# A change to a kernel

A Trainium2 kernel in raw Bass. Each change is traced through the code before it is run; then its result is given, and at the end why.

## The inputs

The reference program's inputs, by name, type and shape:

~~~text
x: float32 [16, 100, 256]
ctx_768: float32 [16, 361, 192]
mask_BxS2_bk0: bool [16, 361]
g_xattn: float32 [4]
g_ffn: float32 [4]
L0_xattn_ln_x_g: float32 [192]
L0_xattn_ln_x_b: float32 [192]
L0_xattn_ln_l_g: float32 [256]
L0_xattn_ln_l_b: float32 [256]
L0_xattn_qn_g: float32 [64]
L0_xattn_kn_g: float32 [64]
L0_xattn_Wq: float32 [256, 256]
L0_xattn_Wkv: float32 [512, 192]
L0_xattn_Wlkv: float32 [512, 256]
L0_xattn_Wo: float32 [256, 256]
L0_xattn_bo: float32 [256]
L0_ffn_router_w: float32 [256, 8]
L0_ffn_router_b: float32 [8]
L0_ffn_w1: float32 [8, 256, 2048]
L0_ffn_b1: float32 [8, 2048]
L0_ffn_w2: float32 [8, 1024, 256]
L0_ffn_b2: float32 [8, 256]
L1_xattn_Wq: float32 [256, 512]
L1_xattn_Wk: float32 [192, 512]
L1_xattn_Wv: float32 [192, 512]
L1_xattn_Wo: float32 [512, 256]
L1_xattn_bo: float32 [256]
L1_ffn_Ws1: float32 [256, 128]
L1_ffn_Ws2: float32 [128, 256]
L1_ffn_W1: float32 [8, 256, 128]
L1_ffn_W2: float32 [8, 128, 256]
L1_ffn_Wr: float32 [256, 8]
L2_xattn_Wq: float32 [256, 256]
L2_xattn_Wk: float32 [256, 192]
L2_xattn_Wv: float32 [256, 192]
L2_xattn_Wo: float32 [256, 256]
L2_xattn_bo: float32 [256]
L2_ffn_gate_w: float32 [8, 256]
L2_ffn_weight: float32 [8, 256, 256]
L3_xattn_ln1_g: float32 [256]
L3_xattn_ln1_b: float32 [256]
L3_xattn_ln2_g: float32 [192]
L3_xattn_ln2_b: float32 [192]
L3_xattn_Wq: float32 [256, 256]
L3_xattn_bq: float32 [256]
L3_xattn_Wk: float32 [192, 256]
L3_xattn_bk: float32 [256]
L3_xattn_Wv: float32 [192, 256]
L3_xattn_bv: float32 [256]
L3_xattn_Wo: float32 [256, 256]
L3_xattn_bo: float32 [256]
L3_ffn_slot_init: float32 [64, 256]
L3_ffn_w1: float32 [512, 128]
L3_ffn_b1: float32 [128]
L3_ffn_w2: float32 [128, 64]
L3_ffn_b2: float32 [64]
L3_ffn_tau: float32 [1]
L3_ffn_Wih: float32 [768, 256]
L3_ffn_Whh: float32 [768, 256]
L3_ffn_bih: float32 [768]
L3_ffn_bhh: float32 [768]
L3_ffn_wq: float32 [256, 64]
L3_ffn_bq: float32 [64]
L3_ffn_wk: float32 [256, 64]
L3_ffn_bk: float32 [64]
L3_ffn_wv: float32 [256, 256]
L3_ffn_bv: float32 [256]
L3_ffn_ln_g: float32 [256]
L3_ffn_ln_b: float32 [256]
L3_ffn_wvp: float32 [256, 256]
L3_ffn_bvp: float32 [256]
L3_ffn_wo: float32 [256, 256]
L3_ffn_bo: float32 [256]
~~~

## The kernel

This version passes the check below. Parts that the changes do not touch are left out, as marked.

~~~python
from contextlib import ExitStack
import concourse.bass as bass
from concourse import mybir
ALU = mybir.AluOpType
ACT = mybir.ActivationFunctionType
F32 = mybir.dt.float32
U8 = mybir.dt.uint8
U32 = mybir.dt.uint32
I32 = mybir.dt.int32
AXX = mybir.AxisListType.X
B, T, D = 16, 100, 256
NC, DC = 361, 192
P = 128
# ... lines 14 to 18 left out
LN_EPS = 1e-5
# ... lines 20 to 24 left out
PAIRS = (2, 4, 2, 0)
# ... lines 26 to 32 left out
STEPS = tuple(len(e) + sum(len(g) for g in gs) for e, gs in zip(EARLY, GROUPS))
NORMS = (2, 1, 1, 2)
MAXES = (2, 1, 1, 1)
E0, HID0 = 8, 1024
TILES0 = (B * T - E0) // P + E0
# ... lines 38 to 43 left out
ALONE = tuple(n for n in AHEAD if n < 8)
BY_STEP = {5: 0, 6: 1, 3: 4, 4: 3, 7: 2}
# ... lines 46 to 52 stand in the diff
SLOT_ROUNDS = B // (2 * SLOTS_AT_ONCE)
PICKED = 2 * B // SLOT_ROUNDS + 3
NTOK = B * T
TILES = -(-NTOK // P)
GROUP = 4 * T
# ... lines 58 to 78 left out
        self.sem, self.before = sem, before
# ... lines 80 to 87 left out
    counts.update(ctx_in0=16 * B, ctx_in1=16 * B, mask_in0=8 * B * (L == 0), mask_in1=8 * B * (L == 0), cleared=1)
# ... lines 89 to 105 left out
def wait_for(eng, signal, count):
    if isinstance(count, int) and count <= 0:
        return
    eng.wait_ge(signal.sem, signal.before + count)
def apart(eng):
    eng.nop(nofuse=True)
def wait_count(eng, sem, count):
    if isinstance(count, int) and count <= 0:
        return
    eng.wait_ge(sem, count)
def pipelined(eng, prepare, attend, finish, n=B):
    prepare(0, 0)
    attend(0, 0, True)
    attend(1, 1, True)
    with eng.Fori(1, n // 2 - 1) as i:
        attend(2 * i, 0, True)
        attend(2 * i + 1, 1, True)
    attend(n - 2, 0, True)
    attend(n - 1, 1, False)
    finish(n - 1, 1)
# ... lines 126 to 134 left out
def in_turn(eng, one, n=B):
    one(0, 0)
    one(1, 1)
    with eng.Fori(1, n // 2) as i:
        one(2 * i, 0)
        one(2 * i + 1, 1)
def flamingo_kernel(nc, a, out):
    ctx = ExitStack()
    with ctx:
        def sb(name, shape, dt=F32):
            return ctx.enter_context(nc.sbuf_tensor(name, shape, dt))
        def ps(name, shape):
            return ctx.enter_context(nc.psum_tensor(name, shape, F32))
        X = sb("X", [P, B, D])
        ident = sb("ident", [P, P])
        gates = sb("gates", [P, 8])
        x_st6 = sb("x_st6", [P, B, 6])
        neg_half = sb("neg_half", [P, 32])
        work = sb("work", [P, WORK])
        bank = [ps(f"bank{i}", [P, 512]) for i in range(8)]
# ... lines 155 to 157 left out
            def take(self, *shape, dt=F32):
                n = 1
                for s in shape:
                    n *= s
                words = n if dt in (F32, U32, I32) else (n + 3) // 4
                v = work[:, self.at:self.at + words]
                self.at += words
                assert self.at <= WORK, self.at
                if dt != F32:
                    v = v.bitcast(dt)[:, 0:n]
                names = " ".join("abcd"[:len(shape)])
                sizes = {"abcd"[i]: s for i, s in enumerate(shape)}
                return v.rearrange(f"p ({names}) -> p {names}", **sizes)
        loads = []
# ... lines 172 to 219 left out
        ew0 = resident(1, "F0_router_w", 2)
        eb0 = row(1, "F0_router_b")
# ... lines 222 to 229 left out
        loaded = [ctx.enter_context(nc.semaphore(f"weights_loaded_{p}")) for p in range(8)]
        n_loads = [0] * 8
# ... lines 232 to 236 left out
        at = []
        for L in range(4):
            before = {n: sum(raised_by_attention(k)[n] for k in range(L)) for n in raised_by_attention(0)}
            at.append(Named(**{n: Signal(sem, before[n]) for n, sem in shared.by_name.items()}))
        mx0 = signals(nc, ctx, "routed", "ln_x rstd_x x_turned x_copied logits route "
# ... lines 242 to 251 left out
        area = Area()
# ... lines 253 to 257 left out
        XN = [area.take(D) for _ in range(2)]
# ... lines 259 to 264 left out
        OT = area.take(4, T)
# ... lines 266 to 279 left out
        KT, V = zip(*[(area.take(2048), area.take(2048)) for _ in range(2)])
# ... lines 281 to 287 left out
        R_bank = bank[5]
        J_bank = (bank[6], bank[7])
        area = Area()
        Fmv, Frs = area.take(B, 2), area.take(B)
        normed = area.at
        FX = [area.take(D) for _ in range(2)]
        FXT = [area.take(2, T) for _ in range(2)]
        LG = [area.take(8) for _ in range(2)]
        V8 = [area.take(8) for _ in range(2)]
        I8 = [area.take(8, dt=U32) for _ in range(2)]
# ... lines 298 to 301 left out
        mixture = area.at
        TXI = area.take(TILES0, dt=I32)
# ... lines 304 to 311 stand in the diff
        NT = [area.take(E0) for _ in range(4)]
        TE = area.take(TILES0, E0)
# ... lines 314 to 316 left out
        area.at = ct_end
# ... lines 318 to 326 left out
        area.at = kv_at
        W1 = [area.take(2, 2 * HID0) for _ in range(2)]
# ... lines 329 to 334 stand in the diff
        GLG, GV8, GI8 = area.take(TILES, 8), area.take(TILES, 8), area.take(TILES, 8, dt=U32)
# ... lines 336 to 340 left out
        area.at = mixture
# ... lines 342 to 350 left out
        area.at = pairs_at
        def pair_buffers(k):
            w = Named(AL=area.take(2, NS), ALP=ALP[k], ALT=area.take(T), AS=area.take(2), AR=area.take(2), DEN=area.take(1),
                      AX=area.take(1), AU=area.take(1), AI=area.take(1), y6=area.take(6), ymv=area.take(2), yrs=area.take(1))
            at, more = area.at, w.by_name
# ... lines 356 to 386 left out
        for dst, n in ((SI, "slot_init2"), (Sb1, "b1"), (Sbq, "bq"), (Sbk, "bk"), (Sg, "ln_g"), (Sb, "ln_b"), (BD, "apart"),
                       (SW2, "w2")):
            slot_loads.append((dst, a["F3_" + n]))
        for dst, n in ((SIT, "slot_initT2"), (SW1, "w1"), (SWih, "WihT"), (SWhh, "WhhT"), (SWq, "wq"), (SWk, "wk"),
                       (SWv, "wv"), (SWvp, "wvp"), (SWo, "wo")):
            slot_loads.append((dst, a["F3_" + n].rearrange("(c p) n -> p c n", p=P)))
        for dst, n in ((Sbih, "bih"), (Sbhh, "bhh"), (Sb2, "b2"), (Sbv, "bv"), (Sbvp, "bvp"), (Sbo, "bo"), (TAU[:, 0:1], "tau")):
# ... lines 394 to 403 left out
        def begin(eng, p):
            if p > 0:
                eng.wait_ge(ended, 4 * p)
# ... lines 407 to 412 left out
        def _(sp):
            sp.dma_start(gates[:, :], a["gates"].rearrange("(o n) -> o n", o=1).broadcast_to([P, 8])).then_inc(start.gates, 16)
            sp.dma_start(ident[:, :], a["ident"]).then_inc(start.consts, 16)
            def first_loads():
                sp.dma_start(X[0:T, :, :], a["x"].rearrange("b t d -> t b d")).then_inc(start.x_loaded, 16)
                for q, dst, src in loads:
                    if q == 0:
                        sp.dma_start(dst, src, allow_slow_non_contiguous=True).then_inc(loaded[q], 16)
            def later_loads():
                sp.wait_ge(start.zeros, 2)
# ... lines 423 to 429 stand in the diff
                    sp.dma_start(dst, src).then_inc(mx3.w_in, 16)
            def store(i, j):
                s = mx0
                sp.wait_ge(s.y_copied, i + 1)
                apart(sp)
                sp.dma_start(sorted_y[bass.ds(i * P, P), :], YR[j][:, :]
# ... lines 436 to 439 left out
            def attention(L):
# ... lines 441 to 445 left out
                def load(t, j):
# ... lines 447 to 462 left out
                    else:
                        wait_for(sp, s.proj, STEPS[L] * (t - 1))
                        apart(sp)
# ... lines 466 to 472 left out
                if L == 1:
# ... lines 474 to 479 stand in the diff
                    load(2 * i, 0)
# ... lines 481 to 483 left out
            def routed_experts():
                begin(sp, 1)
                s = mx0
                sp.wait_ge(s.places, PLACED)
                def rows(i, j):
                    sp.dma_start(TR[j][:, :], sorted_x[bass.ds(i * P, P), :]).then_inc((s.rows_in0, s.rows_in1)[j], 16)
# ... lines 490 to 541 left out
            begin(sp, PHASES)
            for p in range(PHASES):
                if n_loads[p]:
                    sp.wait_ge(loaded[p], 16 * n_loads[p])
            sp.dma_start(out.rearrange("b t d -> t b d"), X[0:T, :, :]).then_inc(stored, 16)
            sp.wait_ge(stored, 16)
        @block.gpsimd
        def _(pool):
            nc.gpsimd.memset(zeros[:, :], 0.0).then_inc(start.zeros, 1)
# ... lines 551 to 556 stand in the diff
                                                 bass.IndirectOffsetOnAxis(PI[0:T, t:t + 1], 0)
                                                 ).then_inc((mx0.gathered0, mx0.gathered1, mx0.gathered2, mx0.gathered3)[group], 16)
            def attention(L):
                s = at[L]
                if L != 1:
                    begin(pool, 2 * L)
                def norms(t, j):
                    if L in (0, 3):
                        wait_for(pool, s.ln_ctx, 10 * t + 7)
# ... lines 566 to 571 stand in the diff
                def rms(t, j):
                    for n, step in enumerate(RMS_STEPS):
                        k = BY_STEP[step]
                        wait_for(pool, s.qk_rms, 10 * t + 2 * n + 2)
                        nc.gpsimd.tensor_tensor(rr[j][:, 4 * k:4 * k + 4], rr[j][:, 4 * k:4 * k + 4], neg_half[:, 0:4],
                                                ALU.pow).then_inc(s.rqk.sem, 1)
                        v = QK[j][:, k, :].rearrange("p (h w) -> p h w", w=HWID[0])
                        r = rr[j][:, 4 * k:4 * k + 4].rearrange("p (n o) -> p n o", o=1).broadcast_to([P, 4, HWID[0]])
                        wait_for(pool, s.rqk, 5 * t + n + 1)
                        nc.gpsimd.tensor_tensor(v, v, r, ALU.mult).then_inc(s.qk_scaled.sem, 1)
# ... lines 582 to 587 stand in the diff
                    rows_back(0)
                    rows_back(1)
# ... lines 590 to 604 left out
            def rstd_x(s, p, last=True):
                begin(pool, p)
                pool.wait_ge(s.ln_x, B + 1)
                nc.gpsimd.tensor_tensor(Frs[0:T, :], Frs[0:T, :], neg_half[0:T, 0:B], ALU.pow).then_inc(s.rstd_x, 1)
                if last:
# ... lines 610 to 616 stand in the diff
                    nc.gpsimd.indirect_dma_start(sorted_x, bass.IndirectOffsetOnAxis(PI[0:T, t:t + 1], 0), XR0[0:T, t, :],
                                                 None).then_inc(s.scattered, 16)
# ... lines 619 to 622 left out
            def add_rows(s):
                for b in range(B):
                    for i in range(b * T // P, ((b + 1) * T - 1) // P + 1):
                        pool.wait_ge((s.moved0, s.moved1)[i % 2], moved_by(i))
                    nc.gpsimd.tensor_tensor(X[0:T, b, :], X[0:T, b, :], YB[0:T, b, :], ALU.add).then_inc(s.resid, 1)
# ... lines 628 to 634 left out
            def slot_mixer():
# ... lines 636 to 638 left out
                pool.wait_ge(s.ln_x, 2 * B + 1)
# ... lines 640 to 656 left out
        def _(act):
            act.wait_ge(start.gates, 16)
            nc.scalar.activation(gates[:, :], gates[:, :], ACT.Tanh).then_inc(start.gates_done, 1)
            act.wait_ge(loaded[0], 16 * n_loads[0])
            nc.scalar.mul(qg0s[:, :], q_gain[:, :], HWID[0] ** -0.5).then_inc(start.scaled, 1)
            act.wait_ge(start.scaled, 1)
            def attention(L):
# ... lines 664 to 741 left out
                def o_copy(t, j):
                    wait_for(act, s.o_turned, t + 1)
                    wait_for(act, s.out, t)
                    if L == 3:
                        for c in range(2):
                            m = CW[c]
# ... lines 748 to 753 stand in the diff
                                       ).then_inc(s.o_copied.sem, 1)
                def v_copy(t, j):
                    wait_for(act, s.valued, t + 1)
                    for m in range(2):
                        ins = nc.scalar.activation(OT[:, 2 + m, :], R_bank[:, m * T:(m + 1) * T], ACT.Identity,
                                                   bias=bv3[:, m:m + 1])
                    ins.then_inc(s.v_copied.sem, 1)
                def prepare(t, j):
                    for n in steps_of(L, t):
                        step(t, j, n)
                def attend(t, j, more):
                    started = not (isinstance(t, int) and t == 0)
                    if L == 3:
                        if started:
                            o_copy(t - 1, 1 - j)
                        if more:
                            step(t + 1, 1 - j, 0)
                        exp(t, j, 0)
                        if started:
                            v_copy(t - 1, 1 - j)
                    else:
                        exp(t, j, 0)
                        exp(t, j, 1)
                        if started:
                            o_copy(t - 1, 1 - j)
                    for n in EARLY[L]:
                        if more and not (L == 3 and n == 0):
                            step(t + 1, 1 - j, n)
                    if PAIRS[L] == 0:
                        for h in range(H):
                            for n in GROUPS[L][h]:
                                if more:
                                    step(t + 1, 1 - j, n)
                            if h + 2 < H:
                                exp(t, j, h + 2)
                    for p in range(PAIRS[L]):
                        if p + 1 < PAIRS[L]:
                            exp(t, j, 2 * p + 2)
                            exp(t, j, 2 * p + 3)
                        for n in GROUPS[L][p]:
                            if more:
                                step(t + 1, 1 - j, n)
# ... lines 796 to 821 left out
                        step(1 if n < 8 else 0, 1 if n < 8 else 0, n)
                    three_deep(act, first_attend, finish)
# ... lines 824 to 833 stand in the diff
                               bank[u % 2][:, 0:4 * T].rearrange("p (m c t) -> p m c t", m=2, c=2)).then_inc(s.x_copied, 1)
            def exp_difference(s, n, lo, hi):
                act.wait_ge(s.route, n)
# ... lines 837 to 845 stand in the diff
                                   ).then_inc(s.rows_copied, 1)
                def tile(i, j, more):
                    for f in range(HID0 // P):
# ... lines 849 to 853 left out
                        if f == 4 and more:
# ... lines 855 to 972 left out
        def _(dve):
# ... lines 974 to 979 stand in the diff
                nc.vector.scalar_tensor_tensor(X[0:T, lo:hi, :], XR0[0:T, lo:hi, :], gates[0:T, 4:5], X[0:T, lo:hi, :],
                                               ALU.mult, ALU.add).then_inc(mx0.resid, 1)
                dve.wait_ge(mx0.resid, group + 1)
            def attention(L):
                s = at[L]
                H, W, NK, CH = HEADS[L], HWID[L], KEYS[L], CHUNKS[L]
                if L != 1:
                    begin(dve, 2 * L)
# ... lines 988 to 1006 left out
                if L > 0:
                    dve.wait_ge(loaded[2 * L], 16 * n_loads[2 * L])
                def ln_ctx_stats(t, j):
                    wait_for(dve, (s.ctx_in0, s.ctx_in1)[j], 32 * (t // 2 + 1))
                    b = 10 * t
                    for c in range(NCH):
                        nc.vector.bn_stats(st6[j][:, c, :], C[j][:, c, :]).then_inc(s.ln_ctx.sem, 1)
                    wait_for(dve, s.ln_ctx, b + 3)
                    apart(dve)
                    for c in range(NCH):
                        nc.vector.bn_aggr(mv[j][:, c, :], st6[j][:, c, :]).then_inc(s.ln_ctx.sem, 1)
                    wait_for(dve, s.ln_ctx, b + 6)
                    nc.vector.tensor_scalar(rs[j][:, 0:3], mv[j][:, 0:3, 1], LN_EPS, None, ALU.add).then_inc(s.ln_ctx.sem, 1)
                def ln_ctx_norm(t, j):
                    wait_for(dve, s.rstd_ctx, t + 1)
                    for c in range(NCH):
                        nc.vector.tensor_scalar(CNorm[j][:, c, :], C[j][:, c, :], mv[j][:, c, 0:1], rs[j][:, c:c + 1],
                                                ALU.subtract, ALU.mult).then_inc(s.ln_ctx.sem, 1)
                def ln_x(t, j, k):
                    b = 4 * (NORMS[L] * t + k)
                    src = X[0:T, bass.ds(t, 1), :] if k == 0 else XN[j][0:T, :]
                    if L == 0 and k == 0 and isinstance(t, int) and t == 0:
                        x_in()
                        dve.wait_ge(loaded[0], 16 * n_loads[0])
# ... lines 1031 to 1038 left out
                def ln_x_norm(t, j, k):
                    src = X[0:T, bass.ds(t, 1), :] if k == 0 else XN[j][0:T, :]
                    dst = XN[j] if k == 0 else XN2[j]
                    wait_for(dve, s.rstd_x, NORMS[L] * t + k + 1)
                    nc.vector.tensor_scalar(dst[0:T, :], src, mv[j][0:T, 3, 0:1], rs[j][0:T, 3:4],
                                            ALU.subtract, ALU.mult).then_inc(s.ln_x.sem, 1)
# ... lines 1045 to 1059 left out
                def maximum(t, j, h):
# ... lines 1061 to 1063 left out
                    if L == 0:
# ... lines 1065 to 1072 left out
                        nc.vector.tensor_scalar(nmax[k][0:T, :], pmax[k][0:T, :], -1.0, None, ALU.mult).then_inc(s.maxed.sem, 1)
# ... lines 1074 to 1083 left out
                def o_scale(t, j):
# ... lines 1085 to 1088 left out
                    if H == 1:
                        nc.vector.tensor_scalar(O[0:T, 0:DC], O_bank[0:T, 0:DC], rinv[0:T, 0:1], None, ALU.mult
                                                ).then_inc(s.o_scaled.sem, 1)
                    else:
                        nc.vector.tensor_tensor(O[0:T, 0:H * W].rearrange("p (h w) -> p h w", h=H),
                                                O_bank[0:T, 0:H * W].rearrange("p (h w) -> p h w", h=H),
# ... lines 1095 to 1109 stand in the diff
                    ln_x(t, j, 0)
                    if L == 0 or (L == 3 and isinstance(t, int) and t == 0):
                        ln_ctx_norm(t, j)
                    ln_x_norm(t, j, 0)
                    if NORMS[L] == 2:
                        ln_x(t, j, 1)
                        ln_x_norm(t, j, 1)
                def prepare(t, j):
                    if L == 1:
                        add_back(0)
                    norms(0, 0)
                    norms(1, 1)
                    if L == 1:
                        add_back(1)
                def attend(t, j, more):
                    two_more = two_follow(t, more)
                    back = L == 1 and isinstance(t, int) and t == 0
                    maximum(t, j, 0)
                    if H > 1:
                        maximum(t, j, 1)
                    if L == 3 and more:
                        wait_for(dve, s.pv, t)
                        ln_ctx_norm(t + 1, 1 - j)
                    if two_more:
                        norms(t + 2, j)
                    started = not (isinstance(t, int) and t == 0)
                    if PAIRS[L] == 0:
                        for h in range(H):
                            probs_copy(t, j, h)
                            if h + 2 < H:
                                maximum(t, j, h + 2)
                            if h == 0 and started:
                                residual(t - 1, 1 - j)
                    for p in range(PAIRS[L]):
                        probs_copy(t, j, 2 * p)
                        probs_copy(t, j, 2 * p + 1)
                        if p + 1 < PAIRS[L]:
                            maximum(t, j, 2 * p + 2)
                            maximum(t, j, 2 * p + 3)
                        if p == 0 and started:
                            residual(t - 1, 1 - j)
                        if p in (1, 2) and back:
                            add_back(p + 1)
                    o_scale(t, j)
                def first_attend(t, q):
# ... lines 1155 to 1166 left out
                    if not (isinstance(t, int) and t == 0):
                        residual(t - 1, 1 - j)
                    if follows(t, 3):
                        ln_x_norm(t + 3, 1 - j, 0)
                        ln_x(t + 3, 1 - j, 1)
                    if follows(t, 2):
                        rms(t + 2, j, 0)
                        rms(t + 2, j, 1)
# ... lines 1175 to 1182 stand in the diff
                        mask_row(t + 2, j)
                        rms(t + 2, j, 4)
                    o_scale(t, j)
                if L == 0:
# ... lines 1187 to 1191 left out
                        rms(0, 0, n)
                    wait_for(dve, s.proj, order_of(0, 2) + 1)
# ... lines 1194 to 1199 stand in the diff
                end(dve)
            def x_stats(s, L):
                wait_for(dve, at[L].x_stats, B)
                for t in range(B):
                    nc.vector.bn_aggr(Fmv[0:T, t, :], x_st6[0:T, t, :]).then_inc(s.ln_x, 1)
# ... lines 1205 to 1215 stand in the diff
                                        ALU.subtract, ALU.mult).then_inc(s.ln_x, 1)
            def choose(s, n, lo, hi):
                m = hi - lo
                dve.wait_ge(s.logits, hi)
# ... lines 1220 to 1226 left out
                nc.vector.tensor_tensor(GED[:, 0, lo:hi], GV8[:, lo:hi, 1], GV8[:, lo:hi, 0], ALU.subtract).then_inc(s.route, 1)
                for i in range(lo, hi):
                    nc.vector.max_index(GI8[:, i, :], GV8[:, i, :], GLG[:, i, :]).then_inc(s.route, 1)
# ... lines 1230 to 1243 left out
            def weighted(out, w, lo, hi):
                m = hi - lo
                return nc.vector.tensor_tensor(out[:, lo:hi, :], out[:, lo:hi, :],
# ... lines 1247 to 1283 stand in the diff
                for k, d in enumerate((1, 2, 4, 8)):
                    src, dst = CUM[k % 2], CUM[1 - k % 2]
                    dve.wait_ge(s.places, n)
                    nc.vector.tensor_copy(dst[:, 0:d, :], src[:, 0:d, :]).then_inc(s.places, 1)
                    nc.vector.tensor_tensor(dst[:, d:B, :], src[:, d:B, :], src[:, 0:B - d, :], ALU.add).then_inc(s.places, 1)
                    n += 2
                dve.wait_ge(s.places, 9)
                nc.vector.tensor_tensor(GT[:, :, :], wide(CUM[0][:, B - 1:B, :].rearrange("p o e -> p e o"), (E0, STEPS0)),
                                        wide(tile_starts[:, :].rearrange("p (o k) -> p o k", o=1), (E0, STEPS0)),
# ... lines 1293 to 1296 left out
                for k, d in enumerate((1, 2, 4)):
                    src, dst = NT[k], NT[k + 1]
                    dve.wait_ge(s.places, n)
                    nc.vector.tensor_copy(dst[:, 0:d], src[:, 0:d]).then_inc(s.places, 1)
                    nc.vector.tensor_tensor(dst[:, d:E0], src[:, d:E0], src[:, 0:E0 - d], ALU.add).then_inc(s.places, 1)
# ... lines 1302 to 1306 left out
                nc.vector.tensor_tensor(NT[1][:, :], NT[3][:, :], NT[0][:, :], ALU.subtract).then_inc(s.places, 1)
                nc.vector.tensor_tensor(CUM[1][:, :, :], CUM[0][:, :, :], bank[3][:, 0:B * E0].rearrange("p (b e) -> p b e", b=B),
                                        ALU.subtract).then_inc(s.places, 1)
                dve.wait_ge(s.places, 20)
                nc.vector.reduce_sum(TX[0][:, :], TE[:, :, :], axis=AXX).then_inc(s.places, 1)
                nc.vector.tensor_scalar(NT[2][:, :], NT[1][:, :], float(P), None, ALU.mult).then_inc(s.places, 1)
                nc.vector.tensor_tensor(PLACE[0:T, :, :], CUM[1][0:T, :, :],
                                        bank[2][0:T, 0:B * E0].rearrange("p (b e) -> p b e", b=B), ALU.add).then_inc(s.places, 1)
                dve.wait_ge(s.places, 23)
                nc.vector.tensor_scalar(TX[1][:, :], TX[0][:, :], float(E0 - 1), None, ALU.min).then_inc(s.places, 1)
# ... lines 1317 to 1321 left out
                nc.vector.tensor_tensor(PLACE[0:T, :, :], PLACE[0:T, :, :], OH[0:T, :, :], ALU.mult).then_inc(s.places, 1)
# ... lines 1323 to 1325 left out
                dve.wait_ge(s.xr_copied, B)
# ... lines 1327 to 1430 left out
            def slot_mixer():
# ... lines 1432 to 1551 left out
                def y_stats(u, k):
# ... lines 1553 to 1555 left out
                    nc.vector.scalar_tensor_tensor(w.Y[:, :], bank[2 * k + 1][:, 0:D], w.AI[:, 0:1], w.S[:, :],
                                                   ALU.mult, ALU.add).then_inc(s.y_stats, 1)
                    dve.wait_ge(s.y_stats, 4 * u + 1)
                    nc.vector.bn_stats(w.y6[:, :], w.Y[:, :]).then_inc(s.y_stats, 1)
                    dve.wait_ge(s.y_stats, 4 * u + 2)
                    apart(dve)
                    nc.vector.bn_aggr(w.ymv[:, :], w.y6[:, :]).then_inc(s.y_stats, 1)
                    dve.wait_ge(s.y_stats, 4 * u + 3)
                    nc.vector.tensor_scalar(w.yrs[:, :], w.ymv[:, 1:2], LN_EPS, None, ALU.add).then_inc(s.y_stats, 1)
# ... lines 1565 to 1573 left out
                def residual(u, k):
                    dve.wait_ge(s.out, u + 1)
                    dve.wait_ge(s.bo_added, u + 1)
                    xt = X[0:T, 2 * u:2 * u + 2, :]
                    nc.vector.scalar_tensor_tensor(xt, bank[2 * k][0:T, :].rearrange("p (m d) -> p m d", m=2), gates[0:T, 7:8], xt,
                                                   ALU.mult, ALU.add).then_inc(s.resid, 1)
# ... lines 1580 to 1595 left out
                else:
                    (routed_experts, squared_experts, linear_experts, slot_mixer)[p // 2]()
# ... lines 1598 to 1603 stand in the diff
                VN = 512 if L == 1 else 256
                MQ = 4 if L == 1 else 2
                if L != 1:
                    begin(pe, 2 * L)
                wait_for(pe, s.cleared, 1)
                pe.wait_ge(loaded[2 * L], 16 * n_loads[2 * L])
                def step(t, q, n):
                    j = q % 2
                    if L == 0:
                        dst = J_bank[parity_of(t, j, n)]
                        wait_for(pe, s.copied, order_of(t, n) - 1)
                    else:
                        place = place_of(L, t, n)
                        dst = J_bank[(j * STEPS[L] + place) % 2]
# ... lines 1618 to 1628 left out
                    def x_turn():
                        wait_for(pe, s.ln_x, 4 * NORMS[L] * (t + 1))
                        src = XN2[j] if NORMS[L] == 2 else XN[j]
                        for c in range(2):
                            ins = tr(dst[:, c * T:(c + 1) * T], src[0:T, c * P:(c + 1) * P], ident[0:T, 0:T])
                        return ins
# ... lines 1635 to 1740 left out
                def o_turn(t, j):
                    wait_for(pe, s.o_scaled, 2 * (t + 1))
                    wait_for(pe, s.resid, 2 * t)
# ... lines 1744 to 1749 stand in the diff
                    for m in range(2):
                        for c in range(2):
                            ins = nc.tensor.matmul(R_bank[:, m * T:(m + 1) * T], wv[3][0:CW[c], c, m * P:(m + 1) * P],
                                                   OT[0:CW[c], c, :], start=(c == 0), stop=(c == 1))
                    ins.then_inc(s.valued.sem, 1)
                def project(t, j):
                    if L == 3:
                        wait_for(pe, s.v_copied, t + 1)
                    else:
                        wait_for(pe, s.o_copied, t + 1)
                    M = H * W // P
# ... lines 1761 to 1766 stand in the diff
                        step(t, j, n)
                def attend(t, j, more):
                    started = not (isinstance(t, int) and t == 0)
                    scores(t, j, 0)
                    if H > 1:
                        scores(t, j, 1)
                    if started:
                        o_turn(t - 1, 1 - j)
                    for n in EARLY[L]:
                        if more:
                            step(t + 1, 1 - j, n)
                        if L == 3 and n == 0 and started:
                            value(t - 1, 1 - j)
                    if L == 3 and started:
                        project(t - 1, 1 - j)
                    if PAIRS[L] == 0:
                        probs_turn(t, j, 0)
                        for h in range(H):
                            if h + 2 < H:
                                scores(t, j, h + 2)
                            if h == 0 and L != 3 and started:
                                project(t - 1, 1 - j)
                            if h + 1 < H:
                                probs_turn(t, j, h + 1)
                            for n in GROUPS[L][h]:
                                if more:
                                    step(t + 1, 1 - j, n)
                            weigh(t, j, h)
                    for p in range(PAIRS[L]):
                        probs_turn(t, j, 2 * p)
                        probs_turn(t, j, 2 * p + 1)
                        if p == 0 and started:
                            project(t - 1, 1 - j)
                        if p + 1 < PAIRS[L]:
                            scores(t, j, 2 * p + 2)
                            scores(t, j, 2 * p + 3)
                        for n in GROUPS[L][p]:
                            if more:
                                step(t + 1, 1 - j, n)
                        weigh(t, j, 2 * p)
                        weigh(t, j, 2 * p + 1)
# ... lines 1808 to 1842 left out
                if L == 0:
                    for n in ALONE:
# ... lines 1845 to 1878 stand in the diff
                pe.wait_ge(s.places, PLACED)
                def rows_turn(i, j):
                    pe.wait_ge((s.rows_in0, s.rows_in1)[j], 16 * (i // 2 + 1))
                    wait_count(pe, s.rows_copied, i)
                    for c in range(2):
                        ins = nc.tensor.transpose(bank[0][:, c * P:(c + 1) * P], TR[j][:, c * P:(c + 1) * P], ident[:, :])
                    ins.then_inc(s.rows_turned, 1)
                def tile(i, j, more):
# ... lines 1887 to 1911 left out
            def pair_turn(s, u):
                wait_count(pe, s.x_copied, u - 1)
                for m in range(2):
                    pe.wait_ge(s.ln_x, B + 1 + 2 * u + m + 1)
# ... lines 1916 to 1918 left out
                ins.then_inc(s.x_turned, 1)
            def turned(i):
                return -(-(i * P + tile_rows(i)) // (2 * T))
            def tile_logits(s, w, i):
                pe.wait_ge(s.x_copied, turned(i))
# ... lines 1924 to 1927 left out
                ins.then_inc(s.logits, 1)
            def squared_experts():
# ... lines 1930 to 1942 left out
                def down(i):
                    k = tile_rows(i)
                    for c in range(1 + E1):
                        q = 5 * i + c // 2
                        if c == 0:
                            last = (i * P + k - 1) // GROUP
# ... lines 1949 to 2164 left out
    for L in range(4):
# ... lines 2166 to 2186 left out
~~~

## The check

Each version is built for the chip and then run in the instruction-level simulator with its race detector on. The run must end, and the outputs must be finite and agree with the reference within bounds. A version can fail by a data race, a semaphore race, a deadlock, NaN or inf, wrong values, a read of memory that it has not written, or a refusal by the build. The simulator fills memory that was never written with NaN and refuses most reads of bytes that still belong to an earlier tile.

## Change 1, to the kernel above

~~~diff
--- before.py
+++ after.py
@@ -46,7 +46,8 @@
 RMS_STEPS = tuple(n for n in ALONE if n in BY_STEP)
 PHASES = 8
 PLACED = 29
-WORK = 26720
+WORK = 26740
+ROUTER_AT, LOGITS_AT = 256, 456
 BATCHES_BACK = ((0, 2), (2, 6), (6, 11), (11, B))
 KEYS_FIRST = (1, 3, 4, 5, 6, 7, 8, 0, 2)
 SLOTS_AT_ONCE = 4
@@ -304,8 +305,6 @@
         PI = area.take(B, dt=I32)
         assert area.at <= ct_at
         OH = area.take(B, E0)
-        LGA, V8A, I8A = area.take(B, E0), area.take(B, 8), area.take(B, 8, dt=U32)
-        I1 = area.take(B)
         CUM = [area.take(B, E0) for _ in range(2)]
         PLACE = area.take(B, E0)
         GT = area.take(E0, STEPS0)
@@ -329,6 +328,9 @@
         assert area.at == kv_end
         area.at = attention_end
         XR0 = area.take(B, D)
+        Rst6, Rmv, Rrs = area.take(6), area.take(2), area.take(1)
+        LG0, V80, I80, I1 = area.take(E0), area.take(8), area.take(8, dt=U32), area.take(B)
+        RX = KT[0][:, 4 * P * PAIRS[0]:4 * P * PAIRS[0] + D]
         area.at = normed
         GX = [area.take(D) for _ in range(4)]
         GXT = area.take(2, NTOK)
@@ -423,7 +425,7 @@
                 sp.dma_start(sorted_x.rearrange("(i p) d -> p i d", p=P),
                              zeros[:, :].rearrange("p (o d) -> p o d", o=1).broadcast_to([P, TILES0, D])).then_inc(mx0.zeroed, 16)
                 for q, dst, src in loads:
-                    if q > 0:
+                    if q > 1:
                         sp.dma_start(dst, src, allow_slow_non_contiguous=True).then_inc(loaded[q], 16)
             def load_slot_weights():
                 for dst, src in slot_loads:
@@ -474,6 +476,9 @@
                     last_stores()
                 if L == 0:
                     first_loads()
+                    for q, dst, src in loads:
+                        if q == 1:
+                            sp.dma_start(dst, src, allow_slow_non_contiguous=True).then_inc(loaded[1], 16)
                 if L == 3:
                     load_slot_weights()
                 with sp.Fori(1, B // 2) as i:
@@ -551,6 +556,9 @@
             nc.gpsimd.memset(ones[:, :], 1.0).then_inc(start.zeros, 1)
             nc.gpsimd.memset(neg_half[:, :], -0.5).then_inc(start.neg_half, 1)
             pool.wait_ge(start.neg_half, 1)
+            def router_rstd(t):
+                wait_count(pool, mx0.ln_x, 3 * t + 2)
+                nc.gpsimd.tensor_tensor(Rrs[0:T, :], Rrs[0:T, :], neg_half[0:T, 0:1], ALU.pow).then_inc(mx0.rstd_x, 1)
             def rows_back(group):
                 for t in range(*BATCHES_BACK[group]):
                     nc.gpsimd.indirect_dma_start(XR0[0:T, t, :], None, sorted_y,
@@ -566,6 +574,8 @@
                         nc.gpsimd.tensor_tensor(rs[j][:, 0:3], rs[j][:, 0:3], neg_half[:, 0:3], ALU.pow
                                                 ).then_inc(s.rstd_ctx.sem, 1)
                     for k in range(NORMS[L]):
+                        if L == 0 and k == 1 and (not isinstance(t, int) or t > 3):
+                            router_rstd(t - 4)
                         wait_for(pool, s.ln_x, 4 * (NORMS[L] * t + k) + 3)
                         nc.gpsimd.tensor_tensor(rs[j][0:T, 3:4], rs[j][0:T, 3:4], neg_half[0:T, 0:1], ALU.pow
                                                 ).then_inc(s.rstd_x.sem, 1)
@@ -582,6 +592,8 @@
                 def attend(t, q):
                     if follows(t, 3):
                         norms(t + 3, (q + 3) % 2)
+                    else:
+                        router_rstd(t - 1)
                     if follows(t, 2):
                         rms(t + 2, q % 2)
                 if L == 1:
@@ -610,7 +622,7 @@
                     end(pool)
             def routed_experts():
                 s = mx0
-                rstd_x(s, 1, last=False)
+                router_rstd(B - 1)
                 pool.wait_ge(s.places, PLACED)
                 pool.wait_ge(s.zeroed, 16)
                 for t in range(B):
@@ -748,6 +760,10 @@
                             ins = nc.scalar.activation(OT[0:m, c, :], R_bank[0:m, c * T:(c + 1) * T], ACT.Identity,
                                                        bias=ctx_bias[3][0:m, c:c + 1], scale=ctx_gain[3][0:m, c:c + 1])
                         ins.then_inc(s.o_copied.sem, 1)
+                    elif L == 0 and not (isinstance(t, int) and t == 0):
+                        nc.scalar.copy(OT[:, :, :].rearrange("p (g m) t -> p g (m t)", g=2),
+                                       R_bank[:, :].rearrange("p (g n) -> p g n", g=2)[:, :, 0:2 * T]
+                                       ).then_inc(s.o_copied.sem, 1)
                     else:
                         m = 4 if L == 1 else 2
                         nc.scalar.copy(OT[:, 0:m, :], R_bank[:, 0:m * T].rearrange("p (m t) -> p m t", m=m)
@@ -824,10 +840,6 @@
                 else:
                     pipelined(act, prepare, attend, finish)
                 end(act)
-            def x_copy(s, t, j):
-                act.wait_ge(s.x_turned, t + 1)
-                nc.scalar.copy(FXT[j][:, :, :], bank[0][:, 0:2 * T].rearrange("p (c t) -> p c t", c=2)
-                               ).then_inc(s.x_copied, 1)
             def pair_copy(s, u):
                 act.wait_ge(s.x_turned, u + 1)
                 nc.scalar.copy(GXT[:, :, 2 * T * u:2 * T * (u + 1)].rearrange("p c (m t) -> p m c t", m=2),
@@ -837,9 +849,9 @@
                 nc.scalar.activation(GED[:, 1, lo:hi], GED[:, 0, lo:hi], ACT.Exp).then_inc(s.exped, 1)
             def routed_experts():
                 s = mx0
-                begin(act, 1)
-                act.wait_ge(loaded[1], 16 * n_loads[1])
-                in_turn(act, lambda t, j: x_copy(s, t, j))
+                act.wait_ge(s.x_turned, 1)
+                nc.scalar.copy(OT[:, 2:4, :], R_bank[:, ROUTER_AT:ROUTER_AT + 2 * T].rearrange("p (c t) -> p c t", c=2)
+                               ).then_inc(s.x_copied, 1)
                 def rows_copy(i, j):
                     act.wait_ge(s.rows_turned, i + 1)
                     nc.scalar.copy(TT[j][:, :, :], bank[0][:, 0:2 * P].rearrange("p (c t) -> p c t", c=2)
@@ -974,6 +986,32 @@
             def x_in():
                 dve.wait_ge(start.x_loaded, 16)
                 dve.wait_ge(start.gates_done, 1)
+            def router_stats(t):
+                wait_for(dve, at[0].x_stats, t + 1)
+                apart(dve)
+                nc.vector.bn_aggr(Rmv[0:T, :], Rst6[0:T, :]).then_inc(mx0.ln_x, 1)
+                wait_count(dve, mx0.ln_x, 3 * t + 1)
+                nc.vector.tensor_scalar(Rrs[0:T, :], Rmv[0:T, 1:2], LN_EPS, None, ALU.add).then_inc(mx0.ln_x, 1)
+            def router_norm(t):
+                wait_count(dve, mx0.rstd_x, t + 1)
+                nc.vector.tensor_scalar(RX[0:T, :], X[0:T, bass.ds(t, 1), :].rearrange("p o d -> p (o d)"),
+                                        Rmv[0:T, 0:1], Rrs[0:T, :], ALU.subtract, ALU.mult).then_inc(mx0.ln_x, 1)
+            def router_keep(t):
+                wait_count(dve, mx0.ln_x, 3 * (t + 1))
+                nc.vector.tensor_copy(XR0[0:T, bass.ds(t, 1), :].rearrange("p o d -> p (o d)"), RX[0:T, :]).then_inc(mx0.xr_copied, 1)
+            def router_logits(t):
+                nc.vector.tensor_tensor(LG0[0:T, :], R_bank[0:T, LOGITS_AT:LOGITS_AT + E0], eb0[0:T, :], ALU.add).then_inc(mx0.route, 1)
+            def router_best(t):
+                wait_count(dve, mx0.route, 4 * t + 1)
+                apart(dve)
+                nc.vector.max(V80[0:T, :], LG0[0:T, :]).then_inc(mx0.route, 1)
+            def router_which(t):
+                wait_count(dve, mx0.route, 4 * t + 2)
+                apart(dve)
+                nc.vector.max_index(I80[0:T, :], V80[0:T, :], LG0[0:T, :]).then_inc(mx0.route, 1)
+            def router_index(t):
+                wait_count(dve, mx0.route, 4 * t + 3)
+                nc.vector.tensor_copy(I1[0:T, bass.ds(t, 1)], I80[0:T, 0:1]).then_inc(mx0.route, 1)
             def add_back(group):
                 lo, hi = BATCHES_BACK[group]
                 dve.wait_ge((mx0.gathered0, mx0.gathered1, mx0.gathered2, mx0.gathered3)[group], 16 * (hi - lo))
@@ -1095,15 +1133,27 @@
                                                 rinv[0:T, 0:H].rearrange("p (h o) -> p h o", o=1).broadcast_to([T, H, W]),
                                                 ALU.mult).then_inc(s.o_scaled.sem, 1)
                 def residual(t, j):
+                    routed = L == 0 and not (isinstance(t, int) and t == 0)
                     wait_for(dve, s.out, t + 1)
                     nc.vector.tensor_tensor(RO[0:T, :], R_bank[0:T, 0:D], bo[L][0:T, :], ALU.add).then_inc(s.resid.sem, 1)
+                    if routed:
+                        router_logits(t - 1)
                     wait_for(dve, s.resid, 2 * t + 1)
                     xt = X[0:T, bass.ds(t, 1), :].rearrange("p o d -> p (o d)")
                     nc.vector.scalar_tensor_tensor(xt, RO[0:T, :], gates[0:T, L:L + 1], xt, ALU.mult, ALU.add
                                                    ).then_inc(s.resid.sem, 1)
+                    if routed:
+                        router_best(t - 1)
                     wait_for(dve, s.resid, 2 * t + 2)
                     apart(dve)
-                    nc.vector.bn_stats(x_st6[0:T, bass.ds(t, 1), :].rearrange("p o n -> p (o n)"), xt).then_inc(s.x_stats.sem, 1)
+                    stats = Rst6[0:T, :] if L == 0 else x_st6[0:T, bass.ds(t, 1), :].rearrange("p o n -> p (o n)")
+                    nc.vector.bn_stats(stats, xt).then_inc(s.x_stats.sem, 1)
+                    if routed:
+                        router_which(t - 1)
+                    if L == 0:
+                        router_stats(t)
+                    if routed:
+                        router_index(t - 1)
                 def norms(t, j):
                     if L in (0, 3):
                         ln_ctx_stats(t, j)
@@ -1175,8 +1225,12 @@
                         rms(t + 2, j, 2)
                     if follows(t, 3):
                         ln_x_norm(t + 3, 1 - j, 1)
+                    if not (isinstance(t, int) and t == 0):
+                        router_norm(t - 1)
                     if follows(t, 2):
                         rms(t + 2, j, 3)
+                    if not (isinstance(t, int) and t == 0):
+                        router_keep(t - 1)
                     probs_copy(t, j, 2)
                     probs_copy(t, j, 3)
                     if follows(t, 2):
@@ -1194,6 +1248,7 @@
                     norms(2, 0)
                     for n in range(5):
                         rms(1, 1, n)
+                    dve.wait_ge(loaded[1], 16 * n_loads[1])
                     three_deep(dve, first_attend, residual)
                 else:
                     pipelined(dve, prepare, attend, residual)
@@ -1205,11 +1260,6 @@
                 dve.wait_ge(s.ln_x, B)
                 nc.vector.tensor_scalar(Frs[0:T, :], Fmv[0:T, :, 1], LN_EPS, None, ALU.add).then_inc(s.ln_x, 1)
                 dve.wait_ge(s.rstd_x, 1)
-            def x_norm(s, t, j):
-                wait_count(dve, s.x_turned, t - 1)
-                nc.vector.tensor_scalar(FX[j][0:T, :], X[0:T, bass.ds(t, 1), :].rearrange("p o d -> p (o d)"),
-                                        Fmv[0:T, bass.ds(t, 1), 0:1].rearrange("p o n -> p (o n)"),
-                                        Frs[0:T, bass.ds(t, 1)], ALU.subtract, ALU.mult).then_inc(s.ln_x, 1)
             def pair_norm(s, t):
                 wait_count(dve, s.x_turned, t // 2 - 1)
                 nc.vector.tensor_scalar(GX[t % 4][0:T, :], X[0:T, t, :], Fmv[0:T, t, 0:1], Frs[0:T, t:t + 1],
@@ -1247,37 +1297,21 @@
                                                w.rearrange("p (m o) -> p m o", o=1).broadcast_to([P, m, 8]), ALU.mult)
             def routed_experts():
                 s = mx0
-                begin(dve, 1)
-                dve.wait_ge(loaded[1], 16 * n_loads[1])
-                x_stats(s, 0)
-                def prepare(t, j):
-                    x_norm(s, t, j)
-                    dve.wait_ge(s.ln_x, B + 1 + t + 1)
-                    nc.vector.tensor_copy(XR0[0:T, bass.ds(t, 1), :].rearrange("p o d -> p (o d)"), FX[j][0:T, :]
-                                          ).then_inc(s.xr_copied, 1)
-                def attend(t, j, more):
-                    if more:
-                        prepare(t + 1, 1 - j)
-                    dve.wait_ge(s.logits, t + 1)
-                    nc.vector.tensor_tensor(LGA[0:T, bass.ds(t, 1), :].rearrange("p o e -> p (o e)"), bank[1][0:T, 0:E0],
-                                            eb0[0:T, :], ALU.add).then_inc(s.route, 1)
-                pipelined(dve, prepare, attend, lambda t, j: None)
-                dve.wait_ge(s.route, B)
-                for t in range(B):
-                    nc.vector.max(V8A[0:T, t, :], LGA[0:T, t, :]).then_inc(s.route, 1)
-                dve.wait_ge(s.route, 2 * B)
-                for t in range(B):
-                    nc.vector.max_index(I8A[0:T, t, :], V8A[0:T, t, :], LGA[0:T, t, :]).then_inc(s.route, 1)
-                dve.wait_ge(s.route, 3 * B)
-                nc.vector.tensor_copy(I1[0:T, :], I8A[0:T, :, 0]).then_inc(s.route, 1)
-                dve.wait_ge(s.route, 3 * B + 1)
+                router_norm(B - 1)
+                router_keep(B - 1)
+                dve.wait_ge(s.logits, 1)
+                router_logits(B - 1)
+                router_best(B - 1)
+                router_which(B - 1)
+                router_index(B - 1)
+                dve.wait_ge(s.route, 4 * B)
                 nc.vector.tensor_tensor(OH[0:T, :, :], iota[0:T, :].rearrange("p (o e) -> p o e", o=1).broadcast_to([T, B, E0]),
                                         I1[0:T, :].rearrange("p (b o) -> p b o", o=1).broadcast_to([T, B, E0]),
                                         ALU.is_equal).then_inc(s.route, 1)
                 def wide(v, dims):
                     return v.broadcast_to([P, *dims])
                 dve.wait_ge(s.ranks, 1)
-                dve.wait_ge(s.route, 3 * B + 2)
+                dve.wait_ge(s.route, 4 * B + 1)
                 nc.vector.tensor_copy(CUM[0][:, :, :], bank[3][:, 0:B * E0].rearrange("p (b e) -> p b e", b=B)
                                       ).then_inc(s.places, 1)
                 n = 1
@@ -1598,6 +1632,17 @@
         @block.tensor
         def _(pe):
             pe.wait_ge(start.consts, 16)
+            def router_turn(t):
+                wait_count(pe, mx0.ln_x, 3 * (t + 1))
+                for c in range(2):
+                    ins = nc.tensor.transpose(R_bank[:, ROUTER_AT + c * T:ROUTER_AT + (c + 1) * T],
+                                              RX[0:T, c * P:(c + 1) * P], ident[0:T, 0:T])
+                return ins
+            def router_logits():
+                for c in range(2):
+                    ins = nc.tensor.matmul(R_bank[0:T, LOGITS_AT:LOGITS_AT + E0], OT[:, 2 + c, :], ew0[:, c, :],
+                                           start=(c == 0), stop=(c == 1))
+                return ins
             def attention(L):
                 s = at[L]
                 H, W, NK, CH = HEADS[L], HWID[L], KEYS[L], CHUNKS[L]
@@ -1744,6 +1789,8 @@
                     for m in range(H * W // P):
                         n, lo = (CW[m], m * HALF) if L == 3 else (P, m * P)
                         ins = nc.tensor.transpose(R_bank[0:n, m * T:(m + 1) * T], O[0:T, lo:lo + n], ident[0:T, 0:T])
+                    if L == 0 and not (isinstance(t, int) and t == 0):
+                        ins = router_turn(t - 1)
                     ins.then_inc(s.o_turned.sem, 1)
                 def value(t, j):
                     wait_for(pe, s.o_copied, t + 1)
@@ -1761,6 +1808,8 @@
                     for m in range(M):
                         ins = nc.tensor.matmul(R_bank[0:T, 0:D], OT[:, (2 if L == 3 else 0) + m, :], wo[L][:, m, :],
                                                start=(m == 0), stop=(m == M - 1))
+                    if L == 0 and not (isinstance(t, int) and t == 0):
+                        ins = router_logits()
                     ins.then_inc(s.out.sem, 1)
                 def prepare(t, j):
                     for n in steps_of(L, t):
@@ -1845,34 +1894,18 @@
                         step(0, 0, n)
                     for n in AHEAD:
                         step(1 if n < 8 else 0, 1 if n < 8 else 0, n)
+                    pe.wait_ge(loaded[1], 16 * n_loads[1])
                     three_deep(pe, first_attend, finish)
                 else:
                     pipelined(pe, prepare, attend, finish)
                 end(pe)
-            def x_turn(s, t, j):
-                pe.wait_ge(s.ln_x, B + 1 + t + 1)
-                wait_count(pe, s.x_copied, t)
-                for c in range(2):
-                    ins = nc.tensor.transpose(bank[0][:, c * T:(c + 1) * T], FX[j][0:T, c * P:(c + 1) * P], ident[0:T, 0:T])
-                ins.then_inc(s.x_turned, 1)
-            def logits(s, w, n_route, t, j):
-                pe.wait_ge(s.x_copied, t + 1)
-                wait_count(pe, s.route, n_route * (t - 1) + 1)
-                for c in range(2):
-                    ins = nc.tensor.matmul(bank[1][0:T, 0:8], FXT[j][:, c, :], w[:, c, :], start=(c == 0), stop=(c == 1))
-                ins.then_inc(s.logits, 1)
             def routed_experts():
                 s = mx0
-                begin(pe, 1)
-                pe.wait_ge(loaded[1], 16 * n_loads[1])
-                def attend(t, j, more):
-                    pe.wait_ge(s.x_copied, t + 1)
-                    if more:
-                        x_turn(s, t + 1, 1 - j)
-                    logits(s, ew0, 1, t, j)
-                pipelined(pe, lambda t, j: x_turn(s, t, j), attend, lambda t, j: None)
+                router_turn(B - 1).then_inc(s.x_turned, 1)
+                pe.wait_ge(s.x_copied, 1)
+                router_logits().then_inc(s.logits, 1)
                 pe.wait_ge(start.zeros, 2)
-                pe.wait_ge(s.route, 3 * B + 2)
+                pe.wait_ge(s.route, 4 * B + 1)
                 choices = OH[0:T, :, :].rearrange("p b e -> p (b e)")
                 nc.tensor.matmul(bank[2][0:T, 0:B * E0], earlier[0:T, 0, :], choices, start=True, stop=True)
                 nc.tensor.matmul(bank[3][:, 0:B * E0], ones[0:T, :], choices, start=True, stop=True).then_inc(s.ranks, 1)
~~~

### Trace

1. Hunks in order.
- WORK 26720→26740; ROUTER_AT=256 and LOGITS_AT=456 are columns of bank[5].
- LGA, V8A, I8A and I1 leave the area after OH.
- Rst6, Rmv, Rrs, LG0, V80, I80, I1 follow XR0; RX is KT[0] words 1024:1280.
- SP: q==1 loads move behind `first_loads()`.
- Pool: `router_rstd` in norms, in attend's tail and in phase 1.
- ACT: L==0 `o_copy` copies four chunks; `x_copy` is replaced by one copy; `begin` and the loaded[1] wait go.
- DVE: router helpers on mx0.ln_x, xr_copied, route; residual and first_attend call them; phase 1 shrinks.
- PE: `router_turn`, `router_logits` in o_turn and project; loaded[1] wait; phase 1 shrinks, route wait is 4B+1.

2. Space. XR0 takes B*D = 4096 words; the new fields take 6+2+1+8+8+8+16 = 49 words (196 bytes). WORK grows by 20. Whether 29 words were spare depends on attention_end, which is left out. An overrun of `work` would stop the build; nothing printed shows that it happens. SBUF growth is 80 bytes per partition, and the total cannot be formed.

3. Bank columns. o_turn for L=0 writes 0:200, router_turn 256:356 and 356:456, the logits 456:464, and project 0:256 on partitions 0:100. All stay below 512. Does a start flag damage a neighbour? Each two-matmul group closes before the next opens on the in-order PE, so clearing the bank's bits, as the Trainium skill describes for the first matmul of a group, meets no open group. The transposes accumulate nothing.

4. ACT copy. R_bank as (g=2, n=256), cut to 0:200, gives columns 0:200 and 256:456. OT (4,100) viewed as g, (m t) gives two runs of 200. The shapes match, and all 128 partitions were written by transposes of 128 columns of input. At t=0 only m=2 is copied, and project(0) does not call router_logits. Consistent.

5. mx0.ln_x by hand. Batch t: bn_aggr → 3t+1, add → 3t+2, norm → 3t+3. Batch 0: residual(0) in DVE attend(1) raises 1 and 2; Pool waits 2 and raises rstd_x to 1; router_norm(0) waits 1 and raises 3; PE waits 3 in o_turn(1), inside PE attend(2). Batch 7: 22, 23, Pool waits 23, rstd_x 8, norm 24, PE waits 24. Batch 15: 46, 47, Pool waits 47 in phase 1, rstd_x 16, norm 48, PE waits 48. Exact.

6. Does Pool run router_rstd once per batch? attend(0) calls norms(3): 3 is not above 3, so no call. attend(1) calls norms(4) → batch 0; attend(12) calls norms(15) → batch 11. attend(13), (14), (15) take the else → 12, 13, 14. Phase 1 → 15. Sixteen calls. It rests on three_deep calling attend for every t and on `follows`; both are left out.

7. Can Pool and DVE block each other? In attend(t) Pool does the k=0 power of t+3, router_rstd(t-1), then the k=1 power. DVE runs residual(t-1), which raises 3(t-1)+2, before `ln_x_norm(t + 3, 1 - j, 0)` and `ln_x(t + 3, 1 - j, 1)`, and calls router_norm(t-1) later. Pool's k=0 power needs nothing behind residual unless hidden lines 1155-1166 lack ln_x(t+3, 0); even then Pool's k=1 count comes after. For t=13, Pool does batch 12 before rms(15), and DVE does residual(12) before rms(15, 0). The order agrees.

8. PE against DVE. o_turn(t-1) in PE attend(t) needs ln_x 3(t-1), from router_norm(t-2) in DVE attend(t-1). That stands before `o_scale(t-1)`, for which o_turn already waits. No new cycle.

9. RX reuse. router_norm(t-1) overwrites RX, last read by router_turn(t-2) in o_turn(t-1). Before it DVE passed residual(t-1), which waits out ≥ t, from project(t-1), after o_turn(t-1) on PE. router_keep(t-2) is an earlier DVE read, covered by residual(t-1)'s waits on `resid`. For the overwrite in phase 1, residual(15) waits out 16, covering router_turn(14). Do KT's own data reach 1024? L=0 has PAIRS 2 and the offset is 4·128·2; L=1 has 4 pairs, which gives exactly 2048. That supports the layout, but the KT writers are hidden.

10. R_bank between engines. DVE reads the logits between the RO add (resid 2t+1) and the X update (2t+2). o_turn(t+1) waits resid 2(t+1), incremented by the later DVE instruction, and VectorE's queue is strict FIFO. The last router_turn(15) waits ln_x 48, behind residual(15). ACT then waits x_turned 1, PE waits x_copied 1, DVE waits logits 1. No two engines overlap on the bank.

11. OT[2:4]. ACT's o_copy(t) waits out ≥ t, whose increment now sits on router_logits' last matmul, the last OT reader. The phase-1 copy follows x_turned, behind project(15) on PE.

12. Small DVE operands. Does each same-engine read of fresh data have its wait? bn_aggr has x_stats t+1, the add 3t+1, keep 3(t+1), max route 4t+1, max_index 4t+2, the copy 4t+3. At t=15 route reaches 64 = 4B; OH waits it and raises 65 = 4B+1, which PE awaits. LG0 has E0=8 columns, as max uses. Rrs is rewritten only after router_norm has read it; Rmv likewise.

13. Removed waits. begin goes from all four compute engines. OH, over the context area, is written after route 64, hence after logits (PE past attention 0), x_copied (ACT past it) and rstd_x 16 (Pool past it). bank[2] and bank[3] are written after route 65. CUM and PLACE follow ranks. The `ended` increments of phase 0 precede those signals in program order on each engine, so phase-1 increments do not overtake them; the body of `end` is hidden.

14. loaded[1]. SP issues q==1 once, and later_loads now takes q > 1: none doubled, none dropped. PE and DVE wait before three_deep. SP waits for nothing behind these waits before it issues the loads.

15. XR0 is now filled during attention 0 from attention_end upward, outside its buffers. `xr_copied` still reaches 16 = B, and DVE awaits it. x_st6 is unwritten at L=0, but its reader `x_stats(s, 0)` is removed too. W1 overlays RX; its load sits behind SP's `wait_ge(s.places, PLACED)`, after the last RX reader.

16. Weighing. Every count and reuse traced closes. The riskiest new access is RX in KT[0], closed for reuse by `wait_for(dve, s.out, t + 1)` in residual; its placement rests on the 4·P·PAIRS stride. The 29-word space question and three_deep remain unseen. The forecast is that the version passes.

Verdict before the run: it passes the check (chance of passing: 80 in 100).

### Result

The version passed the check. It also gave the right result on a Trainium2 chip.

## Why change 1 passed

A near version failed with a data race:

~~~text
RaceCondition: Single-core race (core 0)
READ(work) without proper synchronization with prior op WRITE(work) which is DVE instruction #941, but this READ is only synchronized with DVE instructions through #940.
Prior Instruction I-5945 : DVE TensorCopy wait:S[routed_route]>=63 out=[dt.float32@work_set+26730:[[26740, 100], [1, 1]]] in=[dt.uint32@work_set+26707:[[26740, 100], [1, 1]]]  update:S[routed_route]++1
[cut]
~~~

From that version to this one:

~~~diff
--- before.py
+++ after.py
@@ -1305,5 +1305,5 @@
                 router_which(B - 1)
                 router_index(B - 1)
-                dve.wait_ge(s.route, 3 * B + 1)
+                dve.wait_ge(s.route, 4 * B)
                 nc.vector.tensor_tensor(OH[0:T, :, :], iota[0:T, :].rearrange("p (o e) -> p o e", o=1).broadcast_to([T, B, E0]),
                                         I1[0:T, :].rearrange("p (b o) -> p b o", o=1).broadcast_to([T, B, E0]),
@@ -1312,5 +1312,5 @@
                     return v.broadcast_to([P, *dims])
                 dve.wait_ge(s.ranks, 1)
-                dve.wait_ge(s.route, 3 * B + 2)
+                dve.wait_ge(s.route, 4 * B + 1)
                 nc.vector.tensor_copy(CUM[0][:, :, :], bank[3][:, 0:B * E0].rearrange("p (b e) -> p b e", b=B)
                                       ).then_inc(s.places, 1)
@@ -1906,5 +1906,5 @@
                 router_logits().then_inc(s.logits, 1)
                 pe.wait_ge(start.zeros, 2)
-                pe.wait_ge(s.route, 3 * B + 2)
+                pe.wait_ge(s.route, 4 * B + 1)
                 choices = OH[0:T, :, :].rearrange("p b e -> p (b e)")
                 nc.tensor.matmul(bank[2][0:T, 0:B * E0], earlier[0:T, 0, :], choices, start=True, stop=True)
~~~

The easiest place to break is the new total on `mx0.route`. The old code raised it 3B+2 = 50 times up to and including OH. Now each batch raises it four times (`router_logits`, `router_best`, `router_which`, `router_index`), so all 16 entries of I1 are written at 64 and OH raises 65. `dve.wait_ge(s.route, 4 * B)` holds the OH compare until `router_index(B - 1)` has completed, and `4 * B + 1` holds PE's matmuls on OH.

The near version waited for 3B+1 = 49, already reached inside batch 12. The message names the write: a DVE TensorCopy waiting for 63 = 4·15+3, output at 26730, source at 26707. That is I1 column 15 from I80. The READ is not named; it is likely the OH compare. It is ordered only through #940, likely the `max_index` that supplied 63.

With the OH compare as the READ, the deciding rule is that a DVE read of what an earlier DVE instruction wrote needs a wait that covers the writer, or an explicit drain, between them. The Trainium skill's Vector engine page agrees, measuring stale reads between consecutive DVE instructions. PE's old 50 could likewise pass before OH was written; the printed message does not report that. DVE's later wait for 50 was equally outdated. The near version on a chip: not run.

The trace in hindsight. The forecast was right. Step 12 decided it: waits 4t+1, 4t+2 and 4t+3 inside a batch, which both versions have, then 64 for OH and 65 for PE, the counts that separate the two versions. The message's addresses settle step 2's space doubt: I1 begins at 26715 and ends at 26731, 9 words below WORK = 26740. Steps 5 to 8 rested on `three_deep`, `follows` and the left-out part of the L=0 attends; step 9 on unseen writers of KT; step 15 on the unseen place and load of W1. The pass shows no fault there on the simulated run but does not print those lines.

To carry over. When a change alters how many increments a shared semaphore gets per batch, recompute every later absolute wait on it, including one between two instructions of the same Vector queue.
